# A change to a kernel

A Trainium2 kernel in raw Bass. Each change is traced through the code before it is run; then its result is given, and at the end why.

## The inputs

The reference program's inputs, by name, type and shape:

~~~text
x: float32 [4, 1024, 256]
ctx_1024: float32 [4, 77, 256]
mask_BxS2_bf1: bool [4, 77]
g_xattn: float32 [1]
g_ffn: float32 [1]
L0_xattn_wq_w: float32 [256, 256]
L0_xattn_wq_b: float32 [256]
L0_xattn_wk_w: float32 [256, 256]
L0_xattn_wk_b: float32 [256]
L0_xattn_wv_w: float32 [256, 256]
L0_xattn_wv_b: float32 [256]
L0_xattn_wo_w: float32 [256, 256]
L0_xattn_wo_b: float32 [256]
L0_ffn_wf: float32 [256, 256]
L0_ffn_uf: float32 [256, 256]
L0_ffn_bf: float32 [256]
L0_ffn_wi: float32 [256, 256]
L0_ffn_ui: float32 [256, 256]
L0_ffn_bi: float32 [256]
L0_ffn_wc: float32 [256, 256]
L0_ffn_uc: float32 [256, 256]
L0_ffn_bc: float32 [256]
L0_ffn_wo: float32 [256, 256]
L0_ffn_uo: float32 [256, 256]
L0_ffn_bo: float32 [256]
L0_ffn_in_c: float32 [256]
~~~

## The kernel

This version passes the check below. Parts that the changes do not touch are left out, as marked.

~~~python
from contextlib import ExitStack
import concourse.bass as bass
from concourse import mybir
ALU = mybir.AluOpType
ACT = mybir.ActivationFunctionType
AX = mybir.AxisListType
F32 = mybir.dt.float32
BF16 = mybir.dt.bfloat16
U8 = mybir.dt.uint8
P = 128
B, N, D, H, DH, NK, TOPK = 4, 1024, 256, 16, 16, 77, 64
KD = D // P
T = B * N // P
IT = T // 2
IB = N // (2 * P)
HK = H * NK
DROP = NK - TOPK
HB = 6
HC = P // DH
KC = (HK + P - 1) // P
VW = 3 * (DH + 1)
BIG = 2.0 ** 126
EPS = 1e-5
def chunk_heads(c):
    first = c * P // NK
    return first, (min((c + 1) * P, HK) - 1) // NK - first + 1
def rows(c):
    return min(P, HK - c * P)
def at_least(eng, sem, n, most=None):
    if isinstance(n, int):
        if most is not None:
            n = min(n, most)
        if n <= 0:
            return
    eng.wait_ge(sem, n)
def hold(eng, held, sem, n, most=None):
    if isinstance(n, int):
        at_least(eng, sem, n, most)
        return
    eng.wait_ge(sem, n)
    eng.sem_inc(held, 1)
def pipeline(eng, slot, first, last, begin, end):
    for i in range(first, begin):
        for u in range(2):
            slot(i, u)
    with eng.Fori(begin, end) as i:
        for u in range(2):
            slot(i, u)
    for i in range(end, last):
        for u in range(2):
            slot(i, u)
def end_steps(eng, step):
    for u in range(2):
        step(0, u)
    with eng.Fori(1, IT // 2) as n:
        for u in range(2):
            step(n, u)
def there(t, n=T):
    return not isinstance(t, int) or 0 <= t < n
FIRST, LAST = -2, IT + 3
BEGIN, END = 3, IT - 2
def build(nc, x, ctxT, mask, w_attn, w_ffn, cols, brows, gates, out):
    x_rows = x.rearrange("b n d -> (b n) d")
    out_rows = out.rearrange("b n d -> (b n) d")
    with ExitStack() as stack:
        def sb(name, shape, dt=F32):
            return stack.enter_context(nc.sbuf_tensor(name, shape, dt))
        def ps(name, shape, dt=F32):
            return stack.enter_context(nc.psum_tensor(name, shape, dt))
        def sem(name):
            return stack.enter_context(nc.semaphore(name))
        xres = sb("xres", [P, T, D])
        hpre = sb("hpre", [P, IT, KD * 2 * P])
        state = sb("state", [P, KD, N])
        kbd = sb("kbd", [P, B, KD, HC, NK])
        vbd = sb("vbd", [P, B, KC, VW])
        wa = sb("wa", [P, 4, KD, D])
        wf = sb("wf", [P, 8, KD, D])
        col = sb("col", [P, 7, KD])
        half = sb("half", [P, 7, KD])
        kbias = sb("kbias", [P, KD])
        brow = sb("brow", [P, 2, D])
        gcol = sb("gcol", [P, 2])
        tg = sb("tg", [P, 2])
        tgbo = sb("tgbo", [P, D])
        ident = sb("ident", [P, P])
        mask8 = sb("mask8", [P, B, NK], U8)
        mbias = sb("mbias", [P, B, NK], BF16)
# ... lines 89 to 97 left out
        raw = sb("raw", [P, 2, H, NK])
        neg = sb("neg", [P, 2, H, NK])
        left = sb("left", [P, H, NK])
        kept = sb("kept", [P, 2, H, NK])
# ... lines 102 to 109 left out
        yT = sb("yT", [P, KD, 2, P])
# ... lines 111 to 115 left out
        vals = probT[0:NK, 1, 0:8, :].rearrange("p c n -> p (c n)").rearrange("p (b d) -> p b d", b=B)
        ctx_in = neg[:, 0, :, :].rearrange("p h n -> p (h n)")[:, 0:KD * B * NK]
        ctx_in = ctx_in.rearrange("p (k n) -> p k n", k=KD)
        spare = raw[:, 1].rearrange("p h n -> p (h n)")
        hmask = spare[:, 0:KC * H].rearrange("p (c h) -> p c h", h=H)
        cmask = spare[:, KC * H:KC * H + HC]
        ustate = raw
        ustate_v = raw[:, :, :, :].rearrange("p u h n -> p (u h n)")[:, 0:IB * KD * 2 * P]
        ustate_v = ustate_v.rearrange("p (j n) -> p j n", j=IB)
        hsum = neg[:, :, 0:7, :].rearrange("p u h n -> p u (h n)")[:, :, 0:KD * 2 * P]
        hT = kept[:, :, 0:7, :].rearrange("p u h n -> p u (h n)")[:, :, 0:KD * 2 * P]
        fin = sb("fin", [P, 2, 2 * D])
        s_ps = ps("s_ps", [P, 3, 512])
        pt_ps = [ps(f"pt_ps{n}", [P, 512]) for n in range(2)]
        c_ps = ps("c_ps", [P, 512])
        o_ps = ps("o_ps", [P, 512])
        g_ps = ps("g_ps", [P, 512])
        w_in, ctx_come, ffn_come = sem("w_in"), sem("ctx_come"), sem("ffn_come")
        x_in, held = sem("x_in"), sem("held")
# ... lines 135 to 143 left out
        score_ps, raw_in, neg_in = sem("score_ps"), sem("raw_in"), sem("neg_in")
        min_in, top1_in, left_in, top2_in, top2_cut, kept_in = (
            sem("min_in"), sem("top1_in"), sem("left_in"), sem("top2_in"), sem("top2_cut"), sem("kept_in"))
        mag_in = sem("mag_in")
        probT_ps, probT_in, ctx_ps, rden_in, ctxn_in = (
            sem("probT_ps"), sem("probT_in"), sem("ctx_ps"), sem("rden_in"), sem("ctxn_in"))
        ctxT_ps, ctxT_in, attn_ps, biased, x2_in = (
            sem("ctxT_ps"), sem("ctxT_in"), sem("attn_ps"), sem("biased"), sem("x2_in"))
        yhat_in, yT_ps, yT_in = sem("yhat_in"), sem("yT_ps"), sem("yT_in")
        gate_ps, gate_done, sig_in, fresh_in, state_in = (
            sem("gate_ps"), sem("gate_done"), sem("sig_in"), sem("fresh_in"), sem("state_in"))
        u_ps, u_in, hsum_in, h_in, hT_ps, fin_in = (
            sem("u_ps"), sem("u_in"), sem("hsum_in"), sem("h_in"), sem("hT_ps"), sem("fin_in"))
        stored = [sem(f"stored{u}") for u in range(2)]
        block = stack.enter_context(nc.Block())
        @block.sync
        def _(sp):
            sp.dma_start(ctx_in, ctxT.rearrange("(k p) n -> p k n", p=P)).then_inc(ctx_come, 16)
            sp.dma_start(mask8[:], mask.rearrange("p (b n) -> p b n", b=B)).then_inc(w_in, 16)
            sp.dma_start(col[:], cols.rearrange("p (a k) -> p a k", k=KD)).then_inc(w_in, 16)
            sp.dma_start(brow[:], brows).then_inc(w_in, 16)
            sp.dma_start(gcol[:], gates).then_inc(w_in, 16)
            sp.dma_start(wa[:], w_attn.rearrange("a (k p) n -> p a k n", p=P)).then_inc(w_in, 16)
            def load(i):
                sp.dma_start(xres[:, bass.ds(2 * i, 2), :],
                             x_rows[bass.ds(2 * P * i, 2 * P), :].rearrange("(u p) d -> p u d", p=P)
                             ).then_inc(x_in, 16)
                hold(sp, held, x_in, 16 * i + 16)
            load(0)
            sp.dma_start(wf[:], w_ffn.rearrange("a (k p) n -> p a k n", p=P)).then_inc(ffn_come, 16)
            with sp.Fori(1, IT) as i:
                load(i)
            def store(n, u):
                hold(sp, held, fin_in, 2 * n + u + 1)
                sp.dma_start(out_rows[bass.ds(2 * P * (2 * n + u), 2 * P), :]
                             .rearrange("(u p) d -> p u d", p=P),
                             fin[:, u, :].rearrange("p (u d) -> p u d", u=2)).then_inc(stored[u], 16)
            end_steps(sp, store)
            for u in range(2):
                sp.wait_ge(stored[u], 16 * (IT // 2))
        @block.gpsimd
        def _(pool):
            nc.gpsimd.memset(ident[:], 0.0).then_inc(pool_set, 1)
            nc.gpsimd.memset(cmask, 1.0).then_inc(pool_set, 1)
            nc.gpsimd.memset(hmask, 1.0).then_inc(pool_set, 1)
            nc.gpsimd.memset(minus_half[:], -0.5).then_inc(pool_set, 1)
            nc.gpsimd.memset(first_row[:], 0.0).then_inc(row_set, 1)
            pool.wait_ge(row_set, 1)
            nc.gpsimd.memset(first_row[0:1], 1.0).then_inc(row_set, 1)
            pool.wait_ge(pool_set, 4)
            nc.gpsimd.affine_select(out=ident[:], in_=ident[:], compare_op=ALU.not_equal, fill=1.0, base=0,
                                    pattern=[[-1, P]], channel_multiplier=1).then_inc(pool_set, 1)
            nc.gpsimd.affine_select(out=cmask, in_=cmask, compare_op=ALU.is_ge, fill=0.0, base=0,
                                    pattern=[[-DH, HC]], channel_multiplier=1).then_inc(pool_set, 1)
            nc.gpsimd.affine_select(out=hmask, in_=hmask, compare_op=ALU.is_ge, fill=0.0, base=0,
                                    pattern=[[P, KC], [-NK, H]], channel_multiplier=1).then_inc(pool_set, 1)
            pool.wait_ge(pool_set, 7)
            nc.gpsimd.affine_select(out=cmask, in_=cmask, compare_op=ALU.is_ge, fill=0.0, base=DH - 1,
                                    pattern=[[DH, HC]], channel_multiplier=-1).then_inc(pool_set, 1)
            nc.gpsimd.affine_select(out=hmask, in_=hmask, compare_op=ALU.is_ge, fill=0.0, base=NK - 1,
                                    pattern=[[-P, KC], [NK, H]], channel_multiplier=-1).then_inc(pool_set, 1)
            pool.wait_ge(pool_set, 9)
            for c in range(KC):
                h0, nh = chunk_heads(c)
                ones = vbd[:, :, c, :].rearrange("p b (h d) -> p b h d", d=DH + 1)[:, :, 0:nh, DH]
                nc.gpsimd.tensor_copy(ones, hmask[:, c:c + 1, h0:h0 + nh].broadcast_to([P, B, nh])
                                      ).then_inc(pool_set, 1)
            pool.wait_ge(keys_sb, KD)
            for b in range(1, B):
                for m in range(KD):
                    nc.gpsimd.tensor_tensor(kbd[:, b, m], keysT[:, m, b:b + 1, :].broadcast_to([P, HC, NK]),
                                            cmask.rearrange("p (h o) -> p h o", o=1).broadcast_to([P, HC, NK]),
                                            ALU.mult).then_inc(kbd_set, 1)
            pool.wait_ge(dve_set, 6)
            def inverse_deviation(t, mv, ve, rs, var_in, eps_in, rstd):
                hold(pool, held, var_in, t + 1)
                nc.gpsimd.tensor_scalar(ve[:], mv[:, 1:2], EPS, None, ALU.add).then_inc(eps_in, 1)
                at_least(pool, eps_in, t + 1)
                nc.gpsimd.tensor_tensor(rs[:], ve[:], minus_half[:], ALU.pow).then_inc(rstd, 1)
            def slot(i, u):
                t = 2 * i + u
                k = i - 3
                if u == 0 and there(k, IT):
                    c_now = state[:, :, bass.ds((k % IB) * 2 * P, 2 * P)]
                    hold(pool, held, gate_done, 4 * k + 3)
                    nc.gpsimd.tensor_scalar(sig[:], gate_in[:, 0:2], 0.5, 0.5, ALU.mult, ALU.add
                                            ).then_inc(sig_in, 1)
                    hold(pool, held, sig_in, k + 1)
                    nc.gpsimd.tensor_tensor(sig[:, 0].rearrange("p (k n) -> p k n", k=KD),
                                            sig[:, 0].rearrange("p (k n) -> p k n", k=KD), c_now, ALU.mult
                                            ).then_inc(fresh_in, 1)
                    nc.gpsimd.tensor_tensor(sig[:, 1], sig[:, 1], gate_in[:, 2], ALU.mult
                                            ).then_inc(fresh_in, 1)
                    at_least(pool, gate_ps, 4 * k + 3)
                    hold(pool, held, fresh_in, 2 * k + 2)
                    nc.gpsimd.tensor_tensor(c_now, sig[:, 0].rearrange("p (k n) -> p k n", k=KD),
                                            sig[:, 1].rearrange("p (k n) -> p k n", k=KD), ALU.add
                                            ).then_inc(state_in, 1)
                if there(t + 4):
                    inverse_deviation(t + 4, mv1, ve1, rs1, ln1_var, ln1_eps, rstd1)
                if there(t - 2):
                    inverse_deviation(t - 2, mv2, ve2, rs2, ln2_var, ln2_eps, rstd2)
                if there(t + 1):
                    s, v = t + 1, 1 - u
                    at_least(pool, left_in, s - 1)
                    at_least(pool, min_in, s + 1)
                    nc.gpsimd.tensor_tensor(neg[:, v], raw[:, v],
                                            negmin[:, v].rearrange("p (h o) -> p h o", o=1)
                                            .broadcast_to([P, H, NK]), ALU.add).then_inc(neg_in, 1)
                if there(t + 3):
                    s = t + 3
                    hold(pool, held, xhat_in, s + 1)
                    nc.gpsimd.tensor_tensor(xres[:, bass.ds(s, 1), :], xres[:, bass.ds(s, 1), :],
                                            tgbo[:].rearrange("p (o d) -> p o d", o=1), ALU.add
                                            ).then_inc(biased, 1)
            pipeline(pool, slot, FIRST, LAST + 1, BEGIN, END)
            pool.wait_ge(left_in, T)
            pool.wait_ge(gate_done, 4 * IT)
            pool.wait_ge(u_in, IB)
            def add_parts(n, u):
                k = 2 * n + u
                hold(pool, held, h_in, k - 1)
                nc.gpsimd.tensor_tensor(hsum[:, u:u + 1], hpre[:, bass.ds(k, 1)],
                                        ustate_v[:, bass.ds(k % IB, 1)], ALU.add).then_inc(hsum_in, 1)
            end_steps(pool, add_parts)
        @block.vector
        def _(dve):
            dve.wait_ge(w_in, 80)
            nc.vector.tensor_scalar(kbias[:], col[:, 1], -0.25, None, ALU.mult).then_inc(dve_set, 1)
            nc.vector.tensor_scalar(half[:], col[:], 0.5, None, ALU.mult).then_inc(dve_set, 1)
            nc.vector.tensor_scalar(mbias[:], mask8[:], -BIG, BIG, ALU.mult, ALU.add).then_inc(dve_set, 1)
            nc.vector.tensor_reduce(anyk[:], mask8[:], AX.X, ALU.max).then_inc(dve_set, 1)
            dve.wait_ge(dve_set, 4)
            nc.vector.tensor_scalar(escale[:], anyk[:], -1.0, None, ALU.mult).then_inc(dve_set, 1)
            for j in range(IB):
                nc.vector.tensor_copy(state[:, :, j * 2 * P:(j + 1) * 2 * P],
                                      col[:, 6, :].rearrange("p (k o) -> p k o", o=1)
                                      .broadcast_to([P, KD, 2 * P])).then_inc(state_in, 1)
            dve.wait_ge(act_set, 1)
            nc.vector.tensor_scalar(tgbo[:], brow[:, 1], tg[:, 0:1], None, ALU.mult).then_inc(dve_set, 1)
            dve.wait_ge(pool_set, 9)
            nc.vector.tensor_copy(left[0:NK], ident[0:NK, 0:NK].rearrange("p (o n) -> p o n", o=1)
                                  .broadcast_to([NK, H, NK])).then_inc(dve_set, 1)
            dve.wait_ge(keys_sb, KD)
            for m in range(KD):
                nc.vector.tensor_tensor(kbd[:, 0, m], keysT[:, m, 0:1, :].broadcast_to([P, HC, NK]),
                                        cmask.rearrange("p (h o) -> p h o", o=1).broadcast_to([P, HC, NK]),
                                        ALU.mult).then_inc(kbd_set, 1)
            for b in range(B):
                dve.wait_ge(vals_ps, b + 1)
                nc.vector.tensor_tensor(vals[:, b], (c_ps if b % 2 else o_ps)[0:NK, 0:D], brow[0:NK, 0], ALU.add
                                        ).then_inc(vals_sb, 1)
            for c in range(KC):
# ... lines 297 to 300 left out
                nc.vector.tensor_tensor(v_out, v_in.rearrange("p (b h d) -> p b h d", b=B, d=DH),
                                        hmask[0:rows(c), c:c + 1, h0:h0 + nh].rearrange("p o (h d) -> p o h d", d=1)
                                        .broadcast_to([rows(c), B, nh, DH]), ALU.mult).then_inc(vrow_sb, 1)
            def slot(i, u):
                t = 2 * i + u
# ... lines 306 to 348 left out
                if there(t - 2):
# ... lines 350 to 352 left out
                    nc.vector.tensor_scalar(yhat[:, u:u + 1], xres[:, bass.ds(s, 1), :], mv2[:, 0:1], rs2[:],
                                            ALU.subtract, ALU.mult).then_inc(yhat_in, 1)
                if there(t):
                    at_least(dve, top2_in, t + 1)
                    nc.vector.memset(top2[:, :, DROP - 8:8], -BIG).then_inc(top2_cut, 1)
                if there(t + 4):
                    s = t + 4
                    at_least(dve, xT_ps, s - 1)
                    at_least(dve, rstd1, s + 1)
                    nc.vector.tensor_scalar(xhat[:, u:u + 1], xres[:, bass.ds(s, 1), :], mv1[:, 0:1], rs1[:],
                                            ALU.subtract, ALU.mult).then_inc(xhat_in, 1)
                if there(t - 1):
                    s, v = t - 1, 1 - u
                    cv = c_ps[:, 0:H * (DH + 1)].rearrange("p (h d) -> p h d", d=DH + 1)
                    at_least(dve, ctx_ps, s + 1)
                    nc.vector.reciprocal(rden[:], cv[:, :, DH]).then_inc(rden_in, 1)
                    at_least(dve, ctxT_ps, s - 1)
                    at_least(dve, rden_in, s + 1)
                    nc.vector.tensor_tensor(ctxn[:, v].rearrange("p (h d) -> p h d", d=DH), cv[:, :, 0:DH],
                                            rden[:].rearrange("p (h o) -> p h o", o=1).broadcast_to([P, H, DH]),
                                            ALU.mult).then_inc(ctxn_in, 1)
                if there(t):
                    at_least(dve, probT_ps, 3 * (t - 1))
                    hold(dve, held, top2_cut, t + 1)
                    for h in range(H):
                        mx = nc.vector.match_replace(kept[:, u, h], top2[:, h], left[:, h], -BIG)
                    mx.then_inc(kept_in, 1)
            pipeline(dve, slot, FIRST, LAST + 1, BEGIN, END)
            def finish(n, u):
                k = 2 * n + u
                at_least(dve, stored[u], 16 * n)
                at_least(dve, hT_ps, k + 1)
                nc.vector.scalar_tensor_tensor(fin[:, u, :].rearrange("p (u d) -> p u d", u=2),
                                               pt_ps[u][:].rearrange("p (u d) -> p u d", u=2), tg[:, 1:2],
                                               xres[:, bass.ds(2 * k, 2), :], ALU.mult, ALU.add
                                               ).then_inc(fin_in, 1)
            end_steps(dve, finish)
        @block.scalar
        def _(act):
            act.wait_ge(w_in, 80)
            nc.scalar.activation(tg[:], gcol[:], ACT.Tanh).then_inc(act_set, 1)
            act.wait_ge(dve_set, 2)
            for m in range(KD):
                act.wait_ge(keys_ps, m + 1)
                nc.scalar.activation(keysT[:, m].rearrange("p b n -> p (b n)"), pt_ps[m][:, 0:B * NK],
                                     ACT.Identity, bias=kbias[:, m:m + 1], scale=-0.25).then_inc(keys_sb, 1)
            act.wait_ge(dve_set, 7)
            act.wait_ge(vrow_sb, KC)
            act.wait_ge(kbd_set, KD * B)
            act.wait_ge(pool_set, 9 + KC)
            def exps(i, u, groups):
                s, v, b = 2 * i + u - 1, 1 - u, i // IB if u == 1 else (i - 1) // IB
                at_least(act, ctx_ps, s - 1)
                for g in groups:
                    bank = pt_ps[(u + g) % 2]
                    hold(act, held, probT_ps, 3 * s + g + 1)
                    if g < 2:
                        nc.scalar.activation(probT[:, v, 4 * g:4 * g + 4].rearrange("p c n -> p (c n)"),
                                             bank[:], ACT.Exp, scale=escale[:, bass.ds(b, 1)]
                                             ).then_inc(probT_in, 1)
                    else:
                        nc.scalar.activation(probT[:, v, 8], bank[:, 0:P], ACT.Exp,
                                             scale=escale[:, bass.ds(b, 1)])
                        nc.scalar.activation(probT[0:rows(9), v, 9], bank[0:rows(9), P:2 * P], ACT.Exp,
                                             scale=escale[0:rows(9), bass.ds(b, 1)]).then_inc(probT_in, 1)
            def gate(k, g):
                hold(act, held, gate_ps, 4 * k + g + 1)
                for m in range(KD):
                    src = (g_ps if g < 3 else c_ps)[:, m * 2 * P:(m + 1) * 2 * P]
                    if g < 2:
                        a = nc.scalar.activation(gate_in[:, g, m * 2 * P:(m + 1) * 2 * P], src, ACT.Tanh,
                                                 bias=half[:, 2 + g, m:m + 1], scale=0.5)
                    elif g == 2:
                        a = nc.scalar.activation(gate_in[:, 2, m * 2 * P:(m + 1) * 2 * P], src, ACT.Tanh,
                                                 bias=col[:, 4, m:m + 1])
                    else:
                        a = nc.scalar.activation(hpre[:, bass.ds(k, 1), m * 2 * P:(m + 1) * 2 * P],
                                                 src.rearrange("p (o n) -> p o n", o=1), ACT.Identity,
                                                 bias=col[:, 5, m:m + 1])
                a.then_inc(gate_done, 1)
            def slot(i, u):
                t = 2 * i + u
                k = i - 2
                if there(t - 1):
                    s, v = t - 1, 1 - u
                    at_least(act, kept_in, s + 1)
                    nc.scalar.activation(kept[:, v], kept[:, v], ACT.Abs).then_inc(mag_in, 1)
                if there(t + 1):
                    s, v = t + 1, 1 - u
                    at_least(act, neg_in, s - 1)
                    at_least(act, score_ps, s + 1)
                    flat = raw[:, v].rearrange("p h n -> p (h n)")
                    nc.scalar.activation(flat[:, 0:2 * HB * NK].rearrange("p (a n) -> p a n", a=2),
                                         s_ps[:, 0:2, 0:HB * NK], ACT.Copy)
                    nc.scalar.activation(flat[:, 2 * HB * NK:HK], s_ps[:, 2, 0:HK - 2 * HB * NK],
                                         ACT.Copy).then_inc(raw_in, 1)
                if u == 0 and there(k, IT):
                    at_least(act, gate_ps, 4 * k)
                    at_least(act, yT_ps, k + 1)
                    nc.scalar.activation(yT[:].rearrange("p k u n -> p (k u n)"), pt_ps[0][:], ACT.Copy
                                         ).then_inc(yT_in, 1)
                if there(t + 3):
                    s = t + 3
                    at_least(act, q_ps, i + 1 + u, IT)
                    at_least(act, xT_ps, s + 1)
                    nc.scalar.activation(xT[:, :, 1 - u, :],
                                         pt_ps[1 - u][:, 0:KD * P].rearrange("p (k n) -> p k n", k=KD),
                                         ACT.Copy).then_inc(xT_in, 1)
                if there(t - 1):
                    exps(i, u, (0,))
                if u == 1 and there(k, IT):
                    gate(k, 1)
                if there(t - 1):
                    exps(i, u, (1, 2))
                if u == 0 and there(k, IT):
                    at_least(act, state_in, IB + k)
                    gate(k, 0)
                if u == 1 and there(k, IT):
                    gate(k, 2)
                if there(t - 1):
                    s, v = t - 1, 1 - u
                    at_least(act, attn_ps, s - 1)
                    at_least(act, ctxT_ps, s + 1)
                    nc.scalar.activation(ctxnT[:, v].rearrange("p k n -> p (k n)"), o_ps[:, 0:KD * P],
                                         ACT.Copy).then_inc(ctxT_in, 1)
                if u == 0 and there(i + 1, IT):
                    at_least(act, score_ps, 2 * i + 2)
                    at_least(act, q_ps, i + 2)
                    for m in range(KD):
                        qa = nc.scalar.activation(qT[:, m].rearrange("p u n -> p (u n)"),
                                                  c_ps[:, m * 2 * P:(m + 1) * 2 * P], ACT.Identity,
                                                  bias=col[:, 0, m:m + 1])
                    qa.then_inc(q_in, 1)
                if u == 1 and there(k, IT):
                    gate(k, 3)
            pipeline(act, slot, FIRST, LAST + 1, BEGIN, END)
            act.wait_ge(neg_in, T)
            for j in range(IB):
                act.wait_ge(u_ps, j + 1)
                nc.scalar.activation(ustate_v[:, j], (g_ps if j % 2 else c_ps)[:], ACT.Copy).then_inc(u_in, 1)
            def last_tanh(n, u):
                k = 2 * n + u
                at_least(act, hT_ps, k - 1)
                at_least(act, hsum_in, k + 1)
                nc.scalar.activation(hT[:, u], hsum[:, u], ACT.Tanh).then_inc(h_in, 1)
            end_steps(act, last_tanh)
        @block.tensor
        def _(pe):
            mm = nc.tensor.matmul
            pe.wait_ge(w_in, 80)
            pe.wait_ge(ctx_come, 16)
            for m in range(KD):
                for k in range(KD):
                    last = mm(pt_ps[m][:, 0:B * NK], wa[:, 1, k, m * P:(m + 1) * P], ctx_in[:, k],
                              start=(k == 0), stop=(k == KD - 1))
                last.then_inc(keys_ps, 1)
            for b in range(B):
                if b >= 2:
                    pe.wait_ge(vals_sb, b - 1)
                for k in range(KD):
                    last = mm((c_ps if b % 2 else o_ps)[0:NK, 0:D], ctx_in[:, k, b * NK:(b + 1) * NK],
                              wa[:, 2, k, :], start=(k == 0), stop=(k == KD - 1))
                last.then_inc(vals_ps, 1)
            pe.wait_ge(dve_set, 7)
            pe.wait_ge(vals_sb, B)
# ... lines 518 to 526 left out
            def transposes(s, u, groups):
                for g in groups:
                    at_least(pe, probT_in, 3 * s + (g == 2))
                    for c in range(4 * g, min(4 * g + 4, KC)):
                        last = nc.tensor.transpose(pt_ps[(u + g) % 2][0:rows(c), (c % 4) * P:(c % 4 + 1) * P],
                                                   kept[:, 1 - u].rearrange("p h n -> p (h n)")
                                                   [:, c * P:c * P + rows(c)], ident[:])
                    last.then_inc(probT_ps, 1)
            def gate(k, g, chunks):
                for m in chunks:
                    dst = (g_ps if g < 3 else c_ps)[:, m * 2 * P:(m + 1) * 2 * P]
                    for kk in range(KD):
                        last = mm(dst, wf[:, 2 * g, kk, m * P:(m + 1) * P],
                                  yT[:, kk].rearrange("p u n -> p (u n)"), start=(kk == 0),
                                  stop=(g == 3 and kk == KD - 1))
                    if g < 3:
                        for kk in range(KD):
                            last = mm(dst, wf[:, 2 * g + 1, kk, m * P:(m + 1) * P],
                                      state[:, kk, bass.ds((k % IB) * 2 * P, 2 * P)],
                                      start=False, stop=(kk == KD - 1))
                if chunks[-1] == KD - 1:
                    last.then_inc(gate_ps, 1)
            def slot(i, u):
                t = 2 * i + u
                k = i - 2
                if there(t + 1):
                    s, v, b = t + 1, 1 - u, (i + u) // IB
                    at_least(pe, q_in, i + u + 1)
                    at_least(pe, raw_in, s)
# ... lines 556 to 561 left out
                    for h0, h1 in ((0, HB), (HB, HC), (HC, 2 * HB), (2 * HB, H)):
                        m = h0 // HC
                        o = h0 % HB if h0 < 2 * HB else 0
                        last = mm(s_ps[:, h0 // HB, o * NK:(o + h1 - h0) * NK], qT[:, m, v],
                                  kbd[:, bass.ds(b, 1), m, h0 - m * HC:h1 - m * HC, :]
                                  .rearrange("p b h n -> p (b h n)"), start=False, stop=True,
                                  skip_group_check=True)
                    last.then_inc(score_ps, 1)
                if u == 0 and there(k, IT):
                    at_least(pe, yhat_in, 2 * k + 2)
                    at_least(pe, probT_in, 3 * (t - 1), 3 * T)
                    at_least(pe, xT_in, t + 3, T)
                    for uu in range(2):
                        for m in range(KD):
                            last = nc.tensor.transpose(pt_ps[0][:, m * 2 * P + uu * P:m * 2 * P + (uu + 1) * P],
                                                       yhat[:, uu, m * P:(m + 1) * P], ident[:])
                    last.then_inc(yT_ps, 1)
                if there(t + 3):
                    s = t + 3
# ... lines 581 to 611 left out
                if there(t - 1):
# ... lines 613 to 619 left out
                    for c in range(KC):
# ... lines 621 to 623 left out
                        last = mm(c_ps[:, h0 * (DH + 1):(h0 + nh) * (DH + 1)], probT[0:rows(c), v, c],
                                  vbd[0:rows(c), bass.ds(b, 1), c, 0:nh * (DH + 1)]
                                  .rearrange("p b n -> p (b n)"),
                                  start=(c == 0), stop=(c == KC - 1), skip_group_check=True)
                    last.then_inc(ctx_ps, 1)
                if u == 1 and there(k, IT):
                    gate(k, 2, (1,))
                if there(t - 1):
# ... lines 632 to 634 left out
                    for m in range(KD):
                        last = nc.tensor.transpose(o_ps[:, m * P:(m + 1) * P], ctxn[:, v, m * P:(m + 1) * P],
                                                   ident[:])
                    last.then_inc(ctxT_ps, 1)
                if u == 0 and there(i + 1, IT):
                    at_least(pe, xT_in, 2 * i + 4)
                    at_least(pe, ctxn_in, t, T)
                    at_least(pe, gate_done, 4 * k)
                    for m in range(KD):
                        for kk in range(KD):
                            last = mm(c_ps[:, m * 2 * P:(m + 1) * 2 * P], wa[:, 0, kk, m * P:(m + 1) * P],
                                      xT[:, kk].rearrange("p u n -> p (u n)"), start=(kk == 0),
                                      stop=(kk == KD - 1))
                    last.then_inc(q_ps, 1)
                if there(k, IT):
                    if u == 0:
                        at_least(pe, gate_done, 4 * k + 1)
                        gate(k, 1, (0,))
                    else:
                        at_least(pe, ctxn_in, t, T)
                        at_least(pe, q_in, i + 2, IT)
                        gate(k, 3, (0, 1))
                if there(t - 1):
                    s, v = t - 1, 1 - u
                    at_least(pe, ctxT_in, s + 1)
                    for m in range(KD):
                        last = mm(o_ps[:, D:2 * D], ctxnT[:, v, m], wa[:, 3, m, :], start=(m == 0),
                                  stop=(m == KD - 1))
                    last.then_inc(attn_ps, 1)
            pipeline(pe, slot, FIRST, LAST + 1, BEGIN, END)
            pe.wait_ge(state_in, IB + IT)
            pe.wait_ge(gate_done, 4 * IT)
            pe.wait_ge(ctxn_in, T)
            for j in range(IB):
                bank = g_ps if j % 2 else c_ps
                if j >= 2:
                    pe.wait_ge(u_in, j - 1)
                for m in range(KD):
                    for kk in range(KD):
                        last = mm(bank[:, m * 2 * P:(m + 1) * 2 * P], wf[:, 7, kk, m * P:(m + 1) * P],
                                  state[:, kk, j * 2 * P:(j + 1) * 2 * P], start=(kk == 0), stop=(kk == KD - 1))
                last.then_inc(u_ps, 1)
            pe.wait_ge(probT_in, 3 * T)
            def turn_back(n, u):
                k = 2 * n + u
                at_least(pe, fin_in, k - 1)
                at_least(pe, h_in, k + 1)
                for uu in range(2):
                    for m in range(KD):
                        last = nc.tensor.transpose(pt_ps[u][:, uu * D + m * P:uu * D + (m + 1) * P],
                                                   hT[:, u, m * 2 * P + uu * P:m * 2 * P + (uu + 1) * P],
                                                   ident[:])
                last.then_inc(hT_ps, 1)
            end_steps(pe, turn_back)
def kernel(**inputs):
    import numpy as _np
    import concourse.bacc as _bacc
    from concourse import mybir as _mybir
    from concourse.bass_utils import run_bass_kernel_spmd as _run
    def get(name):
        return _np.asarray(inputs[name])
    def tr(name):
        return get(name).T
    cols = ["L0_xattn_wq_b", "L0_xattn_wk_b", "L0_ffn_bf", "L0_ffn_bi", "L0_ffn_bc", "L0_ffn_bo", "L0_ffn_in_c"]
    arrays = {
        "x": get("x"),
        "ctxT": get("ctx_1024")[:, ::-1].transpose(2, 0, 1).reshape(256, 4 * 77),
        "mask": _np.broadcast_to(get("mask_BxS2_bf1").view(_np.uint8)[:, ::-1].reshape(1, -1), (128, 4 * 77)),
        "w_attn": _np.stack([tr(f"L0_xattn_w{n}_w") for n in "qkvo"]),
        "w_ffn": _np.stack([tr(f"L0_ffn_{m}{n}") for n in "fico" for m in "wu"]),
        "cols": _np.stack([get(n) for n in cols]).reshape(7, 2, 128).transpose(2, 0, 1).reshape(128, 14),
        "brows": _np.broadcast_to(_np.stack([get("L0_xattn_wv_b"), get("L0_xattn_wo_b")]), (128, 2, 256)),
        "gates": _np.broadcast_to(_np.concatenate([get("g_xattn"), get("g_ffn")]), (128, 2)),
    }
    arrays = {f"{n}_dram": _np.ascontiguousarray(a) for n, a in arrays.items()}
    nc = _bacc.Bacc("TRN2", target_bir_lowering=False, num_devices=1)
    args = [nc.dram_tensor(n, a.shape, _mybir.dt.from_np(a.dtype), kind="ExternalInput").ap()
            for n, a in arrays.items()]
    out = nc.dram_tensor("out_dram", (4, 1024, 256), _mybir.dt.float32, kind="ExternalOutput").ap()
    build(nc, *args, out)
    r = _run(nc, [arrays], core_ids=[0])
    return r.results[0]["out_dram"]
~~~

## The check

Each version is built for the chip and then run in the instruction-level simulator with its race detector on. The run must end, and the outputs must be finite and agree with the reference within bounds. A version can fail by a data race, a semaphore race, a deadlock, NaN or inf, wrong values, a read of memory that it has not written, or a refusal by the build. The simulator fills memory that was never written with NaN and refuses most reads of bytes that still belong to an earlier tile.

## Change 1, to the kernel above

~~~diff
--- before.py
+++ after.py
@@ -49,12 +49,8 @@
     for i in range(end, last):
         for u in range(2):
             slot(i, u)
-def end_steps(eng, step):
-    for u in range(2):
-        step(0, u)
-    with eng.Fori(1, IT // 2) as n:
-        for u in range(2):
-            step(n, u)
+def end_step(j):
+    return isinstance(j, int) and 0 <= j < IB - 1
 def there(t, n=T):
     return not isinstance(t, int) or 0 <= t < n
 FIRST, LAST = -2, IT + 3
@@ -70,7 +66,7 @@
         def sem(name):
             return stack.enter_context(nc.semaphore(name))
         xres = sb("xres", [P, T, D])
-        hpre = sb("hpre", [P, IT, KD * 2 * P])
+        hpre = sb("hpre", [P, IT, 2, D])
         state = sb("state", [P, KD, N])
         kbd = sb("kbd", [P, B, KD, HC, NK])
         vbd = sb("vbd", [P, B, KC, VW])
@@ -79,7 +75,7 @@
         col = sb("col", [P, 7, KD])
         half = sb("half", [P, 7, KD])
         kbias = sb("kbias", [P, KD])
-        brow = sb("brow", [P, 2, D])
+        brow = sb("brow", [P, 3, D])
         gcol = sb("gcol", [P, 2])
         tg = sb("tg", [P, 2])
         tgbo = sb("tgbo", [P, D])
@@ -119,12 +115,8 @@
         spare = raw[:, 1].rearrange("p h n -> p (h n)")
         hmask = spare[:, 0:KC * H].rearrange("p (c h) -> p c h", h=H)
         cmask = spare[:, KC * H:KC * H + HC]
-        ustate = raw
-        ustate_v = raw[:, :, :, :].rearrange("p u h n -> p (u h n)")[:, 0:IB * KD * 2 * P]
-        ustate_v = ustate_v.rearrange("p (j n) -> p j n", j=IB)
-        hsum = neg[:, :, 0:7, :].rearrange("p u h n -> p u (h n)")[:, :, 0:KD * 2 * P]
-        hT = kept[:, :, 0:7, :].rearrange("p u h n -> p u (h n)")[:, :, 0:KD * 2 * P]
-        fin = sb("fin", [P, 2, 2 * D])
+        ustate = raw[:].rearrange("p u h n -> p (u h n)")[:, 0:IB * 2 * D]
+        ustate = ustate.rearrange("p (j u d) -> p j u d", j=IB, u=2)
         s_ps = ps("s_ps", [P, 3, 512])
         pt_ps = [ps(f"pt_ps{n}", [P, 512]) for n in range(2)]
         c_ps = ps("c_ps", [P, 512])
@@ -152,9 +144,9 @@
         yhat_in, yT_ps, yT_in = sem("yhat_in"), sem("yT_ps"), sem("yT_in")
         gate_ps, gate_done, sig_in, fresh_in, state_in = (
             sem("gate_ps"), sem("gate_done"), sem("sig_in"), sem("fresh_in"), sem("state_in"))
-        u_ps, u_in, hsum_in, h_in, hT_ps, fin_in = (
-            sem("u_ps"), sem("u_in"), sem("hsum_in"), sem("h_in"), sem("hT_ps"), sem("fin_in"))
-        stored = [sem(f"stored{u}") for u in range(2)]
+        u_ps, u_in, sum_in, last_sum_in, h_in, fin_in, stored = (
+            sem("u_ps"), sem("u_in"), sem("sum_in"), sem("last_sum_in"), sem("h_in"), sem("fin_in"),
+            sem("stored"))
         block = stack.enter_context(nc.Block())
         @block.sync
         def _(sp):
@@ -173,14 +165,13 @@
             sp.dma_start(wf[:], w_ffn.rearrange("a (k p) n -> p a k n", p=P)).then_inc(ffn_come, 16)
             with sp.Fori(1, IT) as i:
                 load(i)
-            def store(n, u):
-                hold(sp, held, fin_in, 2 * n + u + 1)
-                sp.dma_start(out_rows[bass.ds(2 * P * (2 * n + u), 2 * P), :]
-                             .rearrange("(u p) d -> p u d", p=P),
-                             fin[:, u, :].rearrange("p (u d) -> p u d", u=2)).then_inc(stored[u], 16)
-            end_steps(sp, store)
-            for u in range(2):
-                sp.wait_ge(stored[u], 16 * (IT // 2))
+            with sp.Fori(0, IB) as j:
+                for b in range(B):
+                    hold(sp, held, fin_in, B * j + b + 1)
+                    sp.dma_start(out_rows[bass.ds(2 * P * (IB * b + j), 2 * P), :]
+                                 .rearrange("(u p) d -> p u d", p=P),
+                                 xres[:, bass.ds(2 * (IB * b + j), 2), :]).then_inc(stored, 16)
+            sp.wait_ge(stored, 16 * IT)
         @block.gpsimd
         def _(pool):
             nc.gpsimd.memset(ident[:], 0.0).then_inc(pool_set, 1)
@@ -256,16 +247,15 @@
                     nc.gpsimd.tensor_tensor(xres[:, bass.ds(s, 1), :], xres[:, bass.ds(s, 1), :],
                                             tgbo[:].rearrange("p (o d) -> p o d", o=1), ALU.add
                                             ).then_inc(biased, 1)
+                if u == 1 and end_step(i - IT):
+                    last_sum(i - IT)
+            def last_sum(j):
+                pool.wait_ge(u_in, j + 1)
+                pool.wait_ge(gate_done, 4 * IT)
+                k = IB * (B - 1) + j
+                nc.gpsimd.tensor_tensor(hpre[:, k], hpre[:, k], ustate[:, j], ALU.add).then_inc(last_sum_in, 1)
             pipeline(pool, slot, FIRST, LAST + 1, BEGIN, END)
-            pool.wait_ge(left_in, T)
-            pool.wait_ge(gate_done, 4 * IT)
-            pool.wait_ge(u_in, IB)
-            def add_parts(n, u):
-                k = 2 * n + u
-                hold(pool, held, h_in, k - 1)
-                nc.gpsimd.tensor_tensor(hsum[:, u:u + 1], hpre[:, bass.ds(k, 1)],
-                                        ustate_v[:, bass.ds(k % IB, 1)], ALU.add).then_inc(hsum_in, 1)
-            end_steps(pool, add_parts)
+            last_sum(IB - 1)
         @block.vector
         def _(dve):
             dve.wait_ge(w_in, 80)
@@ -377,16 +367,31 @@
                     for h in range(H):
                         mx = nc.vector.match_replace(kept[:, u, h], top2[:, h], left[:, h], -BIG)
                     mx.then_inc(kept_in, 1)
+                if u == 1 and end_step(i - IT):
+                    sums(i - IT)
+                if u == 0 and end_step(i - IT - 1) and i - IT - 1 < IB - 2:
+                    finish(i - IT - 1)
+            def sums(j):
+                dve.wait_ge(u_ps, j + 1)
+                dve.wait_ge(neg_in, T)
+                nc.vector.tensor_tensor(ustate[:, j], s_ps[:, j % 3].rearrange("p (u d) -> p u d", u=2),
+                                        brow[:, 2:3].broadcast_to([P, 2, D]), ALU.add).then_inc(u_in, 1)
+                dve.wait_ge(u_in, j + 1)
+                dve.wait_ge(gate_done, 4 * IT)
+                for b in range(B - 1):
+                    nc.vector.tensor_tensor(hpre[:, IB * b + j], hpre[:, IB * b + j], ustate[:, j], ALU.add
+                                            ).then_inc(sum_in, 1)
+            def finish(j):
+                for b in range(B):
+                    k = IB * b + j
+                    dve.wait_ge(h_in, B * j + b + 1)
+                    nc.vector.scalar_tensor_tensor(xres[:, 2 * k:2 * k + 2], hpre[:, k], tg[:, 1:2],
+                                                   xres[:, 2 * k:2 * k + 2], ALU.mult, ALU.add
+                                                   ).then_inc(fin_in, 1)
             pipeline(dve, slot, FIRST, LAST + 1, BEGIN, END)
-            def finish(n, u):
-                k = 2 * n + u
-                at_least(dve, stored[u], 16 * n)
-                at_least(dve, hT_ps, k + 1)
-                nc.vector.scalar_tensor_tensor(fin[:, u, :].rearrange("p (u d) -> p u d", u=2),
-                                               pt_ps[u][:].rearrange("p (u d) -> p u d", u=2), tg[:, 1:2],
-                                               xres[:, bass.ds(2 * k, 2), :], ALU.mult, ALU.add
-                                               ).then_inc(fin_in, 1)
-            end_steps(dve, finish)
+            finish(IB - 2)
+            sums(IB - 1)
+            finish(IB - 1)
         @block.scalar
         def _(act):
             act.wait_ge(w_in, 80)
@@ -417,19 +422,26 @@
                                              scale=escale[0:rows(9), bass.ds(b, 1)]).then_inc(probT_in, 1)
             def gate(k, g):
                 hold(act, held, gate_ps, 4 * k + g + 1)
+                if g == 3:
+                    nc.scalar.activation(hpre[:, bass.ds(k, 1)].rearrange("p o u d -> p (o u d)"), c_ps[:],
+                                         ACT.Copy).then_inc(gate_done, 1)
+                    return
                 for m in range(KD):
-                    src = (g_ps if g < 3 else c_ps)[:, m * 2 * P:(m + 1) * 2 * P]
+                    src = g_ps[:, m * 2 * P:(m + 1) * 2 * P]
                     if g < 2:
                         a = nc.scalar.activation(gate_in[:, g, m * 2 * P:(m + 1) * 2 * P], src, ACT.Tanh,
                                                  bias=half[:, 2 + g, m:m + 1], scale=0.5)
-                    elif g == 2:
+                    else:
                         a = nc.scalar.activation(gate_in[:, 2, m * 2 * P:(m + 1) * 2 * P], src, ACT.Tanh,
                                                  bias=col[:, 4, m:m + 1])
+                a.then_inc(gate_done, 1)
+            def tanhs(j):
+                for b in range(B):
+                    if b < B - 1:
+                        act.wait_ge(sum_in, (B - 1) * j + b + 1)
                     else:
-                        a = nc.scalar.activation(hpre[:, bass.ds(k, 1), m * 2 * P:(m + 1) * 2 * P],
-                                                 src.rearrange("p (o n) -> p o n", o=1), ACT.Identity,
-                                                 bias=col[:, 5, m:m + 1])
-                a.then_inc(gate_done, 1)
+                        act.wait_ge(last_sum_in, j + 1)
+                    nc.scalar.activation(hpre[:, IB * b + j], hpre[:, IB * b + j], ACT.Tanh).then_inc(h_in, 1)
             def slot(i, u):
                 t = 2 * i + u
                 k = i - 2
@@ -485,17 +497,10 @@
                     qa.then_inc(q_in, 1)
                 if u == 1 and there(k, IT):
                     gate(k, 3)
+                if u == 1 and end_step(i - IT):
+                    tanhs(i - IT)
             pipeline(act, slot, FIRST, LAST + 1, BEGIN, END)
-            act.wait_ge(neg_in, T)
-            for j in range(IB):
-                act.wait_ge(u_ps, j + 1)
-                nc.scalar.activation(ustate_v[:, j], (g_ps if j % 2 else c_ps)[:], ACT.Copy).then_inc(u_in, 1)
-            def last_tanh(n, u):
-                k = 2 * n + u
-                at_least(act, hT_ps, k - 1)
-                at_least(act, hsum_in, k + 1)
-                nc.scalar.activation(hT[:, u], hsum[:, u], ACT.Tanh).then_inc(h_in, 1)
-            end_steps(act, last_tanh)
+            tanhs(IB - 1)
         @block.tensor
         def _(pe):
             mm = nc.tensor.matmul
@@ -534,18 +539,32 @@
                     last.then_inc(probT_ps, 1)
             def gate(k, g, chunks):
                 for m in chunks:
-                    dst = (g_ps if g < 3 else c_ps)[:, m * 2 * P:(m + 1) * 2 * P]
+                    dst = g_ps[:, m * 2 * P:(m + 1) * 2 * P]
                     for kk in range(KD):
-                        last = mm(dst, wf[:, 2 * g, kk, m * P:(m + 1) * P],
-                                  yT[:, kk].rearrange("p u n -> p (u n)"), start=(kk == 0),
-                                  stop=(g == 3 and kk == KD - 1))
-                    if g < 3:
-                        for kk in range(KD):
-                            last = mm(dst, wf[:, 2 * g + 1, kk, m * P:(m + 1) * P],
-                                      state[:, kk, bass.ds((k % IB) * 2 * P, 2 * P)],
-                                      start=False, stop=(kk == KD - 1))
+                        mm(dst, wf[:, 2 * g, kk, m * P:(m + 1) * P],
+                           yT[:, kk].rearrange("p u n -> p (u n)"), start=(kk == 0), stop=False)
+                    for kk in range(KD):
+                        last = mm(dst, wf[:, 2 * g + 1, kk, m * P:(m + 1) * P],
+                                  state[:, kk, bass.ds((k % IB) * 2 * P, 2 * P)],
+                                  start=False, stop=(kk == KD - 1))
                 if chunks[-1] == KD - 1:
                     last.then_inc(gate_ps, 1)
+            def out_input():
+                for uu in range(2):
+                    for kk in range(KD):
+                        last = mm(c_ps[:, uu * D:(uu + 1) * D], yT[:, kk, uu], wf[:, 6, kk, :],
+                                  start=(kk == 0), stop=(kk == KD - 1))
+                last.then_inc(gate_ps, 1)
+            def out_state(j):
+                pe.wait_ge(state_in, IB + IB * (B - 1) + j + 1)
+                pe.wait_ge(raw_in, T)
+                at_least(pe, u_in, j - 2)
+                for uu in range(2):
+                    n = (2 * j + uu) * P
+                    for kk in range(KD):
+                        last = mm(s_ps[:, j % 3, uu * D:(uu + 1) * D], state[:, kk, n:n + P], wf[:, 7, kk, :],
+                                  start=(kk == 0), stop=(kk == KD - 1))
+                last.then_inc(u_ps, 1)
             def slot(i, u):
                 t = 2 * i + u
                 k = i - 2
@@ -653,7 +672,7 @@
                     else:
                         at_least(pe, ctxn_in, t, T)
                         at_least(pe, q_in, i + 2, IT)
-                        gate(k, 3, (0, 1))
+                        out_input()
                 if there(t - 1):
                     s, v = t - 1, 1 - u
                     at_least(pe, ctxT_in, s + 1)
@@ -661,31 +680,10 @@
                         last = mm(o_ps[:, D:2 * D], ctxnT[:, v, m], wa[:, 3, m, :], start=(m == 0),
                                   stop=(m == KD - 1))
                     last.then_inc(attn_ps, 1)
+                if u == 0 and end_step(i - IT):
+                    out_state(i - IT)
             pipeline(pe, slot, FIRST, LAST + 1, BEGIN, END)
-            pe.wait_ge(state_in, IB + IT)
-            pe.wait_ge(gate_done, 4 * IT)
-            pe.wait_ge(ctxn_in, T)
-            for j in range(IB):
-                bank = g_ps if j % 2 else c_ps
-                if j >= 2:
-                    pe.wait_ge(u_in, j - 1)
-                for m in range(KD):
-                    for kk in range(KD):
-                        last = mm(bank[:, m * 2 * P:(m + 1) * 2 * P], wf[:, 7, kk, m * P:(m + 1) * P],
-                                  state[:, kk, j * 2 * P:(j + 1) * 2 * P], start=(kk == 0), stop=(kk == KD - 1))
-                last.then_inc(u_ps, 1)
-            pe.wait_ge(probT_in, 3 * T)
-            def turn_back(n, u):
-                k = 2 * n + u
-                at_least(pe, fin_in, k - 1)
-                at_least(pe, h_in, k + 1)
-                for uu in range(2):
-                    for m in range(KD):
-                        last = nc.tensor.transpose(pt_ps[u][:, uu * D + m * P:uu * D + (m + 1) * P],
-                                                   hT[:, u, m * 2 * P + uu * P:m * 2 * P + (uu + 1) * P],
-                                                   ident[:])
-                last.then_inc(hT_ps, 1)
-            end_steps(pe, turn_back)
+            out_state(IB - 1)
 def kernel(**inputs):
     import numpy as _np
     import concourse.bacc as _bacc
@@ -703,7 +701,7 @@
         "w_attn": _np.stack([tr(f"L0_xattn_w{n}_w") for n in "qkvo"]),
         "w_ffn": _np.stack([tr(f"L0_ffn_{m}{n}") for n in "fico" for m in "wu"]),
         "cols": _np.stack([get(n) for n in cols]).reshape(7, 2, 128).transpose(2, 0, 1).reshape(128, 14),
-        "brows": _np.broadcast_to(_np.stack([get("L0_xattn_wv_b"), get("L0_xattn_wo_b")]), (128, 2, 256)),
+        "brows": _np.broadcast_to(_np.stack([get("L0_xattn_wv_b"), get("L0_xattn_wo_b"), get("L0_ffn_bo")]), (128, 3, 256)),
         "gates": _np.broadcast_to(_np.concatenate([get("g_xattn"), get("g_ffn")]), (128, 2)),
     }
     arrays = {f"{n}_dram": _np.ascontiguousarray(a) for n, a in arrays.items()}
~~~

### Trace

1. The diff in order.
- `end_steps` goes; `end_step(j)` comes: true only for an integer j in 0..IB-2.
- `hpre` becomes [P, IT, 2, D]; `brow` grows to 3 rows; `fin`, `hsum`, `hT` go; `ustate` is a [P, IB, 2, D] view of `raw`.
- Semaphores: `hsum_in`, `hT_ps` and paired `stored` go; `sum_in`, `last_sum_in` and single `stored` come.
- sync: stores from `xres` on `fin_in`, counting `stored`.
- gpsimd: `last_sum(j)` inside `slot` at u=1, plus one after the pipeline.
- vector: `sums(j)` and `finish(j)` inside `slot`, plus tails.
- scalar: gate 3 becomes one Copy of `c_ps`; `tanhs(j)` inside `slot` at u=1.
- tensor: `gate` covers g<3, `out_input` writes `c_ps`, `out_state(j)` writes `s_ps[:, j % 3]` inside `slot` at u=0.
- host: `brows` gains `L0_ffn_bo`.

2. Constants and trips. T = 4·1024/128 = 32, IT = 16, IB = 4. The pipeline runs `slot(i, u)` for i = -2..2 unrolled, 3..13 in the loop, and 14..19 unrolled. `end_step(i - IT)` is true for i = 16, 17, 18 (j = 0, 1, 2). In the loop i is no int, so nothing is emitted there. `finish(i - IT - 1)` at u=0 gives j = 0 at i=17 and j = 1 at i=18; tails supply j = 2 and 3. Each engine thus covers j = 0..3 once.

3. Shapes and host data. `brows` is broadcast to (128, 3, 256) and matches `brow` [P, 3, D]. `hpre` is 512 floats per k in both forms. Removing `fin` frees 4096 bytes per partition and `brow` adds 1024, so space shrinks. `brow[:, 2:3]` is [P, 1, D], broadcast to [P, 2, D]. `sums` has one PSUM input, within VectorE's limit. `last_sum` on gpsimd touches only SBUF. These operands are legal.

4. `out_input`. It computes yT[:, kk, uu].T @ wf[:, 6, kk, :], tokens on partitions, in `c_ps[:, 0:256]` then `[256:512]`. Does the second start spoil the first half? The first group has finished all its matmuls, and by the Trainium skill's PSUM page a starting matmul clears bits and not data, so the first half stands. The increment on the last matmul keeps `gate_ps` at four per k, since gates 0, 1 and 2 each add one. The bias moved from `col[:, 5]` to `brow[:, 2]`, added once in `ustate`; the sum is the same.

5. `out_state(0)` at i=16, u=0 on the tensor engine. It waits `state_in` ≥ 4 + 12 + 0 + 1 = 17. Vector contributes 4, and gpsimd one per k, so 17 arrives after k=12, which gpsimd runs at i=15, u=0 (`k = i - 3`). It waits `raw_in` ≥ 32; scalar issues the copy for s=31 at t=30, i=15. So `s_ps` has been drained and this wait can be met. `u_ps` reaches 1.

6. `sums(0)` on vector at i=16, u=1. `u_ps` ≥ 1 is met by step 5. `neg_in` ≥ 32 comes from gpsimd's s=31 at i=15, u=0, so gpsimd's reads of `raw` through `neg_in` are closed before `ustate` overwrites it. The add then brings `u_in` to 1. Next comes `dve.wait_ge(gate_done, 4 * IT)`, that is 64, before any `sum_in` increment.

7. Who raises `gate_done`, and when? Scalar does, once per `gate` call. Its slot calls gate 0 at u=0 and gates 1, 2, 3 at u=1, with `k = i - 2`. The new g == 3 branch increments once and returns; the other branch increments once after its loop. So four per k, and 64 arrives with `gate(15, 3)`, at i=17, u=1. At the end of the gates of i=16 (k=14) the count is 4·15 = 60.

8. What stands on scalar between 60 and 64? At i=16, u=1, after `gate(14, 3)`, the slot ends with `if u == 1 and end_step(i - IT): tanhs(i - IT)`. This is tanhs(0), and its first line is `act.wait_ge(sum_in, (B - 1) * j + b + 1)` = `sum_in` ≥ 1. The only increment of `sum_in` is in `sums` on vector, after the `gate_done` ≥ 64 wait of step 6.

Could an earlier `sums` have raised `sum_in`? No: j = 0 is the first, by step 2. Could other code raise `gate_done`? The only printed increments are in `gate` on scalar, whose slot is printed whole. A wait on scalar's own instruction stream stops its later instructions, so gate(15, ·) at i=17 is never issued.

The cycle is therefore: scalar at i=16 waits for `sum_in` 1; vector at i=16 waits for `gate_done` 64; the last four counts lie behind scalar's wait.

9. Does gpsimd offer a way out? Its `last_sum(0)` at i=16, u=1 waits `u_in` ≥ 1 and then `gate_done` ≥ 64, so it stops at 60 too. It closes a second cycle: scalar's gate(15, 0) at i=17 first needs `at_least(act, state_in, IB + k)` = 19, which is the update of k=14, and gpsimd issues that at i=17, u=0, after its stalled `last_sum(0)`. Even without tanhs(0), this pair would block.

10. The tensor engine and sync afterwards. Tensor at i=17, u=0 can use `yhat_in` 32, which vector issues at t=33 before `sums(0)` in the slot, so it may begin k=15, but those results meet no reader on scalar. Sync waits for `fin_in` ≥ 1; `finish(0)` lies at i=17 on vector, behind its stalled wait. Nothing outside the cycle releases it.

11. Remaining places, briefly. `finish` reads `hpre` after `h_in` and writes `xres`; the store waits `fin_in`, and sync's order of (j, b) equals vector's order. The final `stored` ≥ 256 equals 16·16. The final k for the tails, 12 + 3 = 15, is in range. The left-out `slot` lines on vector and tensor cannot lower a count or skip the literal waits in printed code.

12. Weighing. No refusal by the build follows from shapes or space, and no unordered access was found before i=16. The scalar–vector cycle is certain on every schedule: a wait for all 64 gates was placed in a slot that scalar must pass before issuing the last four. The gpsimd cycle is a second, later-ranked instance of the same thing. The forecast is that the run does not end.

Verdict before the run: it deadlocks (chance of passing: 3 in 100).

### Result

The version deadlocked.

~~~text
DeadlockException: Deadlock detected!
simulate(): machine quiescent with 20 timeline(s) still parked — deadlock:
  core 0 I-1768: parked on SemWait { wait: SyncWait { sync_type: semaphore, id: 153, ant_name: Some("gate_done"), wait_mode: sem_ge_imm, wait_value: Some(64), wait_reg: None }, receive_overhead_ns: 7 }
  core 0 I-2265: parked on SemWait { wait: SyncWait { sync_type: semaphore, id: 159, ant_name: Some("sum_in"), wait_mode: sem_ge_imm, wait_value: Some(1), wait_reg: None }, receive_overhead_ns: 8 }
[cut]
~~~

## Trying a fix

Steps 6 to 9 found it: I-1768 is parked on `gate_done` 64, I-2265 on `sum_in` 1; the rest is cut. A repair must make `sums` and `last_sum` wait only for the `hpre` entries they read: 4·(9 + j) and 4·(13 + j).

~~~diff
--- before.py
+++ after.py
@@ -252,6 +252,6 @@
             def last_sum(j):
                 pool.wait_ge(u_in, j + 1)
-                pool.wait_ge(gate_done, 4 * IT)
                 k = IB * (B - 1) + j
+                pool.wait_ge(gate_done, 4 * k + 4)
                 nc.gpsimd.tensor_tensor(hpre[:, k], hpre[:, k], ustate[:, j], ALU.add).then_inc(last_sum_in, 1)
             pipeline(pool, slot, FIRST, LAST + 1, BEGIN, END)
@@ -378,5 +378,5 @@
                                         brow[:, 2:3].broadcast_to([P, 2, D]), ALU.add).then_inc(u_in, 1)
                 dve.wait_ge(u_in, j + 1)
-                dve.wait_ge(gate_done, 4 * IT)
+                dve.wait_ge(gate_done, 4 * (IB * (B - 2) + j + 1))
                 for b in range(B - 1):
                     nc.vector.tensor_tensor(hpre[:, IB * b + j], hpre[:, IB * b + j], ustate[:, j], ALU.add
~~~

Vector now waits for 36 to 48 and gpsimd for 52 to 64. For j = 0, 1, 2 all counts stand by `gate(14, 3)`, before `tanhs(0)`; the 64 of j = 3 is met before `tanhs(3)`. Gate increments come from scalar in order, so each count covers its entries. The new risk is an ordering that 64 gave incidentally, through left-out lines or at `xres`; the printed waits appear to cover it. A pass is likely. Chance of passing: 86 in 100.

The patched version passed the check.

The pass confirms that the run ends with correct values and no race reported, and the patched version was not run on a chip. It does not show what each edit does alone, since both ran together. The patch cures the fault: each count is that of the highest `hpre` entry read. It gives up no part of the change, and the sums of j = 0, 1 and 2 stay in the pipeline's last slots. The try says too much where it says what a repair must do: at j = 0 any count up to 60 is met by `gate(14, 3)`, before `tanhs(0)`, so other counts that cover the entries read would end the wait too.

## Why change 1 failed

The rule, from the code, is that a wait ahead of its own release cannot end. Before the change the printed waits for the full count stood only after `pipeline(pool, ...)` and `pipeline(pe, ...)`, and scalar issued all its gates before any wait on the tail sums. A chip would hang too; the Trainium skill's hang page names unsatisfiable semaphore waits.

The trace in hindsight. Steps 6 to 8 decided it, and their counts hold when recounted: four `gate_done` per k and 60 after k=14. Also recounted are `state_in` 17 after k=12 at i=15, `neg_in` 32 at i=15 and `stored` 256.

Step 9's second cycle through `last_sum(0)` and `state_in` 19 holds in the code. The printed message does not separate it from the first, and the patched version has neither, but no run tested the second cycle alone.

Step 11's statements on the store order and the tail indices agree with the code. The failing run stopped before it could test them; the patched version ran them in the simulator.

To carry over. When tail work that once followed a pipeline is moved into its last slots, recompute every wait that demanded the pipeline's full count. Check that the engine raising that count does not first meet a wait on the moved work, or on work that stands behind the moved wait in another engine's stream.
